# A change to a kernel

A Trainium2 kernel in raw Bass. Each change is traced through the code before it is run; then its result is given, and at the end why.

## The inputs

From the reference program:

~~~python
kernel_name = 'mk_gnn_preln_d2_gnn_r8_703ef8'
~~~

The reference program's inputs, by name, type and shape:

~~~text
x: float32 [6250, 256]
src: int32 [106250]
dst: int32 [106250]
edge_weight: float32 [106250]
L0_gnn_ln6_g: float32 [256]
L0_gnn_ln6_b: float32 [256]
L0_gnn_W6: float32 [256, 256]
L0_gnn_b6: float32 [256]
L0_gnn_ln7_g: float32 [256]
L0_gnn_ln7_b: float32 [256]
L0_gnn_W7: float32 [256, 256]
L0_gnn_b7: float32 [256]
L0_gnn_Wp: float32 [256, 256]
L0_gnn_bp: float32 [256]
L1_gnn_gat_W: float32 [256, 256]
L1_gnn_att_src: float32 [4, 64]
L1_gnn_att_dst: float32 [4, 64]
L1_gnn_gat_bias: float32 [256]
L1_gnn_prelu1_a: float32 [256]
L1_gnn_Wq: float32 [256, 256]
L1_gnn_bq: float32 [256]
L1_gnn_Wk: float32 [256, 256]
L1_gnn_bk: float32 [256]
L1_gnn_Wv: float32 [256, 256]
L1_gnn_bv: float32 [256]
L1_gnn_Wskip: float32 [256, 256]
L1_gnn_bskip: float32 [256]
L1_gnn_prelu2_a: float32 [256]
~~~

## The kernel

This version passes the check below. Parts that the changes do not touch are left out, as marked.

~~~python
from contextlib import ExitStack
import concourse.bass as bass
from concourse import mybir
F32 = mybir.dt.float32
I32 = mybir.dt.int32
I16 = mybir.dt.int16
ALU = mybir.AluOpType
ACT = mybir.ActivationFunctionType
P = 128
N = 6250
E = 106250
D = 256
# ... lines 13 to 18 left out
NT = -(-N // P)
NP = NT * P
NW = NP + P
ROW = 260
RW = D + 1
AGW = 264
AW = D + 3
SLOTS = P + 32
UW = 16
GW = UW * P
NGW = NC // UW
NBW = 4
# ... lines 31 to 48 left out
    def chain(self, ins):
        self.k += 1
        ins.then_inc(self.sem, 1)
        self.eng.wait_ge(self.sem, self.base + self.k)
        return ins
# ... lines 54 to 76 left out
def first_layer(nc, m, a):
    TB = 4
    NTB = NGW // TB
    B = 16
    A = SLOTS // B
    LB = 7
    NLB = NT // LB
    CW = D + 1
    LD, ST, KN = 16, 32, 10
    NH = NBW * UW
# ... lines 87 to 89 left out
    with ExitStack() as c:
        tag = "g1_"
        sb = lambda n, s, d=F32: c.enter_context(nc.sbuf_tensor(tag + n, s, d))
        sem = semaphores(nc, c, tag)
        psb = lambda n: c.enter_context(nc.psum_tensor(tag + n, [P, 512], F32))
# ... lines 95 to 100 left out
        a_, o1r, o2, w6r = sb("a", [P, D]), sb("o1", [P, RW]), sb("o2", [P, D]), sb("w6r", [P, 2, D])
        nb, lt = w6r[:, 0, :], w6r[:, 1, :]
        crep = o2[:].rearrange("p (k n) -> p k n", k=2)
        o1, td, base6 = o1r[:, 0:D], sb("td", [P, 1]), sb("base6", [P, D])
        st1, mv1, sd1, rd = sb("st1", [P, 6]), sb("mv1", [P, 2]), sb("sd1", [P, 1]), sb("rd", [P, 1])
        gcol, ccol, c6w = sb("gcol", [P, 2]), sb("ccol", [P, 2]), sb("c6w", [P, D])
# ... lines 107 to 109 left out
        hsum, hsq, hvar = sb("hsum", [P, NT]), sb("hsq", [P, NT]), sb("hvar", [P, NT])
        facs, rinv = sb("facs", [P, NT, 3]), sb("rinv", [P, NT])
        sums = m.gq[0:TB * A, 0:NTB * TB * B].rearrange("p (t g b) -> p t g b", t=NTB, g=TB)
        part, al = sb("part", [NGW, SLOTS]), sb("al", [NGW, 2 * P])
        d0c, d0k, d0m, shm, blk, eb = (sb("d0c", [NGW, 1], I32), sb("d0k", [NGW, 3], I32), sb("d0m", [NGW, 3]), sb("shm", [NGW, 4]),
                                       sb("blk", [NGW, 1]), sb("eb", [NGW, NT + 1]))
        degT, deg, pos, dis = sb("degT", [NT, P]), sb("deg", [P, NT]), sb("pos", [P, NT]), sb("dis", [P, NT])
        srI, srF, shF, sr16 = sb("srI", [P, 2, NH], I32), sb("srF", [P, NH]), sb("shF", [P, NH]), sb("sr16", [NH, P], I16)
# ... lines 118 to 120 left out
        nww, baw, xbw = sb("nww", [1, NGW + 1]), sb("baw", [1, NGW + 1]), sb("xbw", [1, NGW + 1])
        relz, wxx = sb("relz", [P, UW]), sb("wxx", [P, UW])
        zrow = sb("zrow", [P, 2, AGW])
        dstR, loF, hiF = m.lastE[:].bitcast(I32), sb("loF", [P, NC]), sb("hiF", [P, NC])
        lo = m.mk[:, 0:2 * UW * TB * B].rearrange("p (r n) -> p r n", r=2)
        hi = m.mk[:, 2 * UW * TB * B:2 * UW * TB * (A + B)].rearrange("p (r n) -> p r n", r=2)
# ... lines 127 to 133 stand in the diff
        psX, ps, psT, psO = (psb(n) for n in ("psX", "ps", "psT", "psO"))
        psZ = psO[:, 0:2 * NGW].rearrange("p (j g) -> p j g", j=2)
        psD = psT[:, 128:128 + NGW]
        s_x = [sem(f"x{j}") for j in range(NLB)]
        s_t1 = [sem(f"t1{j}") for j in range(NLB)]
        s_g = [[sem(f"gath{b}{q}") for q in range(UW // QW)] for b in range(NBW)]
        s_sl = [sem(f"sl{b}") for b in range(NBW)]
        (s_set, s_var, s_sd, s_nm, s_nrm, s_sqr, s_fac, s_fsd, s_dl, s_ld, s_si, s_w, s_w6, s_sr, s_srt, s_sr16, s_srow, s_v, s_d0,
         s_rel, s_rel2, s_lo, s_hi, s_mm, s_sums, s_wst, s_part, s_ct, s_rr, s_tab, s_xo, s_xm, s_xq, s_accz, s_acc, s_ast, s_dg,
         s_al, s_mm2, s_sq, s_dis, s_col, s_lh, s_lk, s_lr, s_fill, s_fw, s_fp, s_z, s_z1, s_fin) = (sem(n) for n in (
             "set", "var", "sd", "nm", "nrm", "sqr", "fac", "fsd", "dl", "ld", "si", "w", "w6", "sr", "srt", "sr16", "srow", "v", "d0",
             "rel", "rel2", "lo", "hi", "mm", "sums", "wst", "part", "ct", "rr", "tab", "xo", "xm", "xq", "accz", "acc", "ast", "dg",
             "al", "mm2", "sq", "dis", "col", "lh", "lk", "lr", "fill", "fw", "fp", "z", "z1", "fin"))
# ... lines 147 to 150 left out
        rows = lambda t_: t_[0:NP, :].rearrange("(t p) n -> p t n", p=P)
        batch = lambda j: slice(j * LB, j * LB + LB)
        WLOADS = ((m.w7, "W7T"), (m.wp, "WpT"), (m.wv, "Wv"), (m.wsk, "Wskip"))
        NWL = len(WLOADS) + len(m.ROWS) + 1
        turned_of = lambda b: (oh[:].rearrange("p u e -> p (u e)"), m.mk[:, 0:UW * P])[b % 2]
        @block.gpsimd
        def _(pool):
            nc.gpsimd.memset(m.ones[:], 1.0)
            nc.gpsimd.memset(m.eps[:], LN_EPS)
            nc.gpsimd.memset(m.ident[:], 0.0).then_inc(s_set, 1)
# ... lines 161 to 168 left out
            nc.gpsimd.memset(zrow[:], 0.0).then_inc(s_set, 1)
# ... lines 170 to 175 left out
            for g in range(NGW):
# ... lines 177 to 180 left out
                if g == NBW:
                    pool.wait_ge(s_col, 16)
# ... lines 183 to 187 left out
            for u in range(EARLY2):
                pool.indirect_dma_start(m.gathered(D)[:, 0, u, :], None, m.t2, IOA(ap=m.srcI[:, u:u + 1], axis=0)).then_inc(m.ahead2[u // QW], 16)
        @block.sync
        def _(sp):
            with nc.allow_non_contiguous_dma(reason="first destination of each group"):
                sp.dma_start(d0w[0:1, 0:NGW], a["ends"][0:1, :, 0]).then_inc(s_dl, 16)
                sp.dma_start(d0c[:], a["ends"][0:1, :, 0].rearrange("a g -> g a")).then_inc(s_dl, 16)
            for j in range(1, NLB, 2):
                sp.dma_start(h[:, batch(j), 0:D], rows(a["x"])[:, batch(j), :]).then_inc(s_x[j], 16)
                if j == 1:
                    sp.dma_start(dstR, a["dst_cols"]).then_inc(s_ld, 16)
                    sp.dma_start(m.wF[:, 0:NC], a["w_cols"]).then_inc(s_ld, 16)
            sp.dma_start(m.srcI[:], a["src_cols"]).then_inc(s_si, 16)
            sp.wait_ge(s_set, 2)
            sp.dma_start(m.t1[NP:NW, :], zrow[:, 0, 0:AW]).then_inc(s_z1, 16)
            with nc.allow_non_contiguous_dma(reason="two vectors as columns"):
# ... lines 204 to 237 stand in the diff
                    sp.dma_start(m.wsum.rearrange("(t g a b) -> g a t b", g=TB, a=A, b=B)[gi],
# ... lines 239 to 256 stand in the diff
                sp.wait_ge(s_own, n * LD + LD)
                hold(m, sp)
            def store(n, start):
                sp.wait_ge(s_res, n + 1)
                sp.wait_ge(s_st, n * ST + ST)
                hold(m, sp)
                sp.dma_start(m.x1[bass.ds(start, P), :], o1r[:]).then_inc(s_st, 16)
                sp.dma_start(m.t2[bass.ds(start, P), :], o2[:]).then_inc(s_st, 16)
# ... lines 265 to 283 left out
            sp.dma_start(m.t2[bass.ds(last, P), :], o2[:]).then_inc(s_fin, 16)
            sp.dma_start(m.x1[bass.ds(last, P), :], o1r[:]).then_inc(s_st, 16)
# ... lines 286 to 288 left out
            sp.wait_ge(s_z, 16 * 9)
        @block.vector
        def _(dve):
# ... lines 292 to 310 left out
            def table():
# ... lines 312 to 314 left out
                y.chain(nc.vector.tensor_scalar(d0h[:], d0w[0:1, 0:NGW], 5, None, ALU.arith_shift_right))
                nc.vector.tensor_copy(d0f[:, 0, :], d0w[0:1, 0:NGW])
                nc.vector.tensor_scalar(d0f[:, 1, :], d0h[:], 2.0, None, ALU.mult).then_inc(s_d0, 1)
                y.chain(nc.vector.memset(zero[:], 0.0))
                y.chain(nc.vector.tensor_tensor(spw[0:1, 0:NGW], d0w[0:1, 1:NGW + 1], d0w[0:1, 0:NGW], ALU.subtract))
# ... lines 320 to 325 stand in the diff
                y.chain(nc.vector.tensor_scalar(nww[0:1, 0:NGW], exw[:], 1.0, None, ALU.add))
                y.chain(nc.vector.tensor_tensor_scan(inw[:], nww[0:1, 0:NGW], zero[0:1, 0:NGW], 0.0, ALU.add, ALU.add))
                y.chain(nc.vector.memset(baw[0:1, 0:1], 0.0))
                y.chain(nc.vector.tensor_copy(baw[0:1, 1:NGW + 1], inw[:]))
                y.chain(nc.vector.tensor_tensor_scan(inw[:], exw[:], zero[0:1, 0:NGW], 0.0, ALU.add, ALU.add))
# ... lines 331 to 337 left out
                y.chain(nc.vector.tensor_tensor(cw[:, 1:NGW + 1, 3], d0w[0:1, 1:NGW + 1], rew[0:1, 1:NGW + 1], ALU.subtract))
# ... lines 339 to 342 left out
                y.chain(nc.vector.memset(m.wF[:, NC:NC + UW], 0.0))
            def shifts():
                dve.wait_ge(s_set, 2)
                nc.vector.tensor_scalar(m.steps[:], m.iota[:, 0:NT], float(P), None, ALU.mult)
                y.chain(nc.vector.tensor_scalar(m.first[:], m.iota[:, 0:NT], 0.0, None, ALU.is_equal))
                y.chain(nc.vector.memset(d0c[0:1, :], 0))
                y.chain(nc.vector.tensor_scalar(d0k[:, 0:1], d0c[:], 7, None, ALU.arith_shift_right))
                y.chain(nc.vector.tensor_scalar(d0k[:, 1:2], d0c[:], P - 1, None, ALU.bitwise_and))
                y.chain(nc.vector.tensor_scalar(d0k[:, 2:3], d0c[:], 31, None, ALU.bitwise_and))
                y.chain(nc.vector.tensor_scalar(d0k[:, 1:2], d0k[:, 1:2], 5, None, ALU.arith_shift_right))
                y.chain(nc.vector.tensor_copy(d0m[:], d0k[:]))
                nc.vector.tensor_scalar(shm[:], m.iota[0:NGW, 0:4], d0m[:, 1:2], None, ALU.is_equal)
                y.chain(nc.vector.tensor_scalar(blk[:], d0m[:, 0:1], 1.0, None, ALU.add))
                y.chain(nc.vector.tensor_scalar(eb[:], m.iota[0:NGW, 0:NT + 1], blk[:, 0:1], None, ALU.is_equal))
                dve.wait_ge(s_rel2, 1)
                nc.vector.tensor_scalar(m.rcolW[:, 0:NGW], psD, m.iotap[:, 0:1], None, ALU.is_equal)
            grp = lambda t_: t_.rearrange("p (g u) -> p g u", u=UW)
            wide = lambda j: psZ[:, j].unsqueeze(2).broadcast_to([P, NGW, UW])
            def places():
# ... lines 362 to 365 left out
            def halves():
# ... lines 367 to 369 left out
            def high():
                y.chain(nc.vector.tensor_copy(hiF[:], dstR))
                y.chain(nc.vector.tensor_tensor(grp(hiF[:]), grp(hiF[:]), wide(1), ALU.subtract))
            def own_sources():
# ... lines 374 to 378 left out
            def extra_windows():
                dve.wait_ge(s_accz, 1)
                hold(m, dve)
                dve.sem_inc(s_tab, 1)
                total, = load_wide(nc, m, dve, NGW, ("xb",))
                hold(m, dve)
                with dve.If(total > 0):
                    with dve.Fori(0, NGW) as g:
                        d0, nwin, xb = load_wide(nc, m, dve, g, ("d0", "nwin", "xb"))
                        hold(m, dve)
                        with dve.If(nwin > 1):
                            with dve.Fori(1, nwin) as i:
                                e1 = xb + i
                                nc.vector.tensor_copy(wxx[:], m.wF[:, bass.ds(g * UW, UW)])
                                nc.vector.tensor_scalar(relz[:], m.relW[:, bass.ds(g * UW, UW)], m.steps[:, bass.ds(i, 1)], None,
                                                        ALU.subtract).then_inc(s_xo, 1)
                                dve.wait_ge(s_xo, e1 * 2 - 1)
                                hold(m, dve)
                                for u in range(UW):
                                    last = nc.vector.tensor_scalar(oh[:, u, :], m.iota[:], relz[:, u:u + 1], None, ALU.is_equal)
                                last.then_inc(s_xo, 1)
                                dve.wait_ge(s_xm, e1)
                                hold(m, dve)
                                to = acc[0:1, bass.ds(window_start(nc, d0, i), P)]
                                nc.vector.tensor_tensor(to, to, psX[0:1, 0:P], ALU.add).then_inc(s_xq, 1)
                                dve.wait_ge(s_xq, e1)
# ... lines 405 to 411 stand in the diff
            for j in range(1, NLB):
                stats(j)
                between[j - 1]()
# ... lines 415 to 425 stand in the diff
                if t >= 2:
                    dve.wait_ge(s_mm, t - 1)
                y.k += 1
                nc.vector.tensor_tensor(four(hi[:, t % 2], A), upto(A), each(hiF[:], A), ALU.is_equal).then_inc(s_v, 1)
# ... lines 430 to 442 stand in the diff
                dve.wait_ge(s_t1[j], 16)
            dve.wait_ge(s_sqr, 4)
            for b in range(NBW):
# ... lines 446 to 456 stand in the diff
            for k in range(4):
                last = nc.vector.scalar_tensor_tensor(al[:, k * 32:k * 32 + SLOTS], part[:], shm[:, k:k + 1],
                                                      al[:, k * 32:k * 32 + SLOTS], ALU.mult, ALU.add)
# ... lines 460 to 470 stand in the diff
            nc.vector.tensor_scalar(deg[:], deg[:], 1e-30, None, ALU.max).then_inc(s_sq, 1)
            dve.wait_ge(s_fsd, 1)
            y.chain(nc.vector.reciprocal(rinv[:], facs[:, :, 0]))
            dve.wait_ge(s_sq, 2)
            y.chain(nc.vector.reciprocal(dis[:], dis[:]))
            y.chain(nc.vector.tensor_tensor(facs[:, :, 2], dis[:], pos[:], ALU.mult))
            nc.vector.tensor_tensor(facs[:, :, 1], facs[:, :, 2], rinv[:], ALU.mult).then_inc(s_dis, 1)
            for b in range(NBW):
                for i in range(4):
# ... lines 480 to 483 left out
                    nc.vector.tensor_tensor(pick[:, b % 2, us], hot[:, b, us].unsqueeze(2).broadcast_to([P, UB, 2, NT]),
                                            psW[:, i, 0:UB * 2 * NT].rearrange("p (u t v) -> p u v t", v=2, t=NT),
# ... lines 486 to 497 left out
            dve.wait_ge(s_w, 16 * NWL)
            dve.sem_inc(s_fp, 1)
            z = Tally(dve, s_chain)
            def spread(k, w, t, b, q):
# ... lines 502 to 505 left out
                nc.vector.tensor_tensor(wx[:, us], m.wF[:, bass.ds(k * UW + q * QW, QW)], G[:, b, us, QC], ALU.mult).then_inc(s_wx, 1)
                dve.wait_ge(s_wx, w * 4 + q + 1)
                hold(m, dve)
                for u in range(q * QW, q * QW + QW):
                    nc.vector.tensor_scalar(oh[:, u, :], m.iota[:], relx[:, u:u + 1], wx[:, u:u + 1],
                                            ALU.is_equal, ALU.mult).then_inc(s_oh, 1)
# ... lines 512 to 558 left out
        def _(pe):
            pe.wait_ge(s_set, 2)
            pe.wait_ge(s_d0, 1)
            nc.tensor.matmul(psO[:, 0:2 * NGW], m.ones[0:1, :], d0f[:].rearrange("a j g -> a (j g)"), start=True, stop=True).then_inc(s_rel, 1)
            pe.wait_ge(s_d0, 2)
            nc.tensor.matmul(psD, m.ones[0:1, :], rewf[0:1, 0:NGW], start=True, stop=True).then_inc(s_rel2, 1)
# ... lines 565 to 568 left out
            with pe.If(total > 0):
                with pe.Fori(0, NGW) as g:
                    nwin, xb = load_wide(nc, m, pe, g, ("nwin", "xb"))
                    hold(m, pe)
                    with pe.If(nwin > 1):
                        with pe.Fori(1, nwin) as i:
# ... lines 575 to 577 left out
                            for u in range(UW):
                                last = nc.tensor.matmul(psX[0:1, 0:P], wxx[:, u:u + 1], oh[:, u, :],
# ... lines 580 to 582 left out
            for c_ in range(NCH):
                n_ = min(P, NC - c_ * P)
                to = psX[0:n_, c_ * P:c_ * P + P] if c_ < 4 else ps[0:n_, (c_ - 4) * P:(c_ - 3) * P]
                last = nc.tensor.transpose(to, m.relW[:, c_ * P:c_ * P + n_], m.ident[:])
            last.then_inc(s_ct, 1)
            pe.wait_ge(s_sr, 1)
            nc.tensor.transpose(psT[0:NH, 0:P], srF[:], m.ident[:]).then_inc(s_srt, 1)
            for t in range(NTB):
                pe.wait_ge(s_lo, t + 1)
                pe.wait_ge(s_hi, t + 1)
                to = psW[0:TB * A, t // 8, t % 8 * TB * B:(t % 8 + 1) * TB * B]
                for u in range(UW):
# ... lines 595 to 600 stand in the diff
                last = nc.tensor.matmul(psT[:, 0:D], m.ones[:], m.w6[:, k, :], start=(k == 0), stop=(k == 1))
            last.then_inc(s_fp, 1)
            pe.wait_ge(s_rr, 1)
# ... lines 604 to 614 stand in the diff
                pe.wait_ge(s_lh, b + 1)
                for i in range(4):
                    if b > 0:
                        pe.wait_ge(s_lr, b * 4 - 3 + i)
                    for u in range(i * UB, i * UB + UB):
                        last = nc.tensor.matmul(psW[:, i, u % UB * 2 * NT:(u % UB + 1) * 2 * NT], turned_of(b)[:, u * P:u * P + P],
                                                facs[:, :, 0:2], start=True, stop=True)
                    last.then_inc(s_lk, 1)
            def node_turn(n):
                pe.wait_ge(s_add, n + 1)
                hold(m, pe)
                nc.tensor.transpose(psT[:, 0:P], a_[:, 0:P], m.ident[:])
                nc.tensor.transpose(psT[:, P:2 * P], a_[:, P:2 * P], m.ident[:]).then_inc(s_turn, 1)
            def node_multiply(n):
                pe.wait_ge(s_lt, n + 1)
                hold(m, pe)
                nc.tensor.matmul(psO[:, 0:D], lt[:, 0:P], m.w6[:, 0, :], start=True, stop=False)
                nc.tensor.matmul(psO[:, 0:D], lt[:, P:2 * P], m.w6[:, 1, :], start=False, stop=True).then_inc(s_prod, 1)
# ... lines 633 to 660 left out
        def _(act):
            for j in range(0, NLB, 2):
                act.dma_start(h[:, batch(j), 0:D], rows(a["x"])[:, batch(j), :]).then_inc(s_x[j], 16)
# ... lines 664 to 674 left out
            def squares(j):
                act.wait_ge(s_nrm, j + 1)
                act.wait_ge(s_t1[j], 16)
                for t in range(j * LB, j * LB + LB):
                    last = nc.scalar.activation(h[:, t, 0:D], h[:, t, 0:D], ACT.Square, accum_out=hsq[:, t:t + 1])
                last.then_inc(s_sqr, 1)
            deviation(0)
            for j in range(NLB):
                act.wait_ge(s_nm, j + 1)
                normalise(j, range(0, LB - 2))
                if j + 1 < NLB:
                    deviation(j + 1)
                normalise(j, range(LB - 2, LB)).then_inc(s_nrm, 1)
            act.wait_ge(s_ct, 1)
            whole, over = NC // P, NC % P
            nc.scalar.activation(rr[:, 0:4, :].rearrange("p c e -> p (c e)"), psX[:], ACT.Copy)
            nc.scalar.activation(rr[:, 4:whole, :].rearrange("p c e -> p (c e)"), ps[:, 0:(whole - 4) * P], ACT.Copy)
            nc.scalar.activation(rr[0:over, whole, :], ps[0:over, (whole - 4) * P:(whole - 3) * P], ACT.Copy).then_inc(s_rr, 1)
            act.wait_ge(s_srt, 1)
# ... lines 694 to 699 stand in the diff
            nc.scalar.activation(dis[:], deg[:], ACT.Sqrt).then_inc(s_sq, 1)
            def node(n):
                act.wait_ge(s_turn, n + 1)
                hold(m, act)
                nc.scalar.activation(lt, psT[:, 0:D], ACT.Copy).then_inc(s_lt, 1)
                act.wait_ge(s_var1, n + 1)
# ... lines 706 to 709 left out
            with act.Fori(0, NGW) as k:
                nwin, past = load_pack(nc, m, act, k)
                base = past + k
                with act.Fori(0, nwin) as i:
# ... lines 714 to 717 left out
                    nc.scalar.activation(stage[:], ps[:, 0:CW], ACT.Copy).then_inc(s_ev, 1)
# ... lines 719 to 721 left out
def second_layer(nc, m, a_in):
    tag = "g2_"
    table, resid = m.t2, m.x1
    bias = m.row("b7")
    LD, ST, KN = 48, 32, 5
    with ExitStack() as c:
        sb = lambda n, s, d=F32: c.enter_context(nc.sbuf_tensor(tag + n, s, d))
        sem = semaphores(nc, c, tag)
        psb = lambda n: c.enter_context(nc.psum_tensor(tag + n, [P, 512], F32))
# ... lines 731 to 738 left out
        lt, t3 = sb("lt", [P, 3, D]), sb("t3", [P, AGW])
        st, mv, sd, rd = sb("st", [P, 6]), sb("mv", [P, 2]), sb("sd", [P, 1]), sb("rd", [P, 1])
        ps, psT, psO, psP, psG = (psb(n) for n in ("ps", "psT", "psO", "psP", "psG"))
# ... lines 742 to 752 left out
        s_ew, s_w, s_d0, s_rel, s_seg, s_pw, s_mst, s_mask, s_fin = (sem(n) for n in ("ew", "w", "d0", "rel", "seg", "pw", "mst", "mask", "fin"))
        WLOADS = ((gw, "gat_W"), (gwT, "gat_WT"), (att, "att"), (wqT, "WqT"), (wkb, "WkTb"))
        block = c.enter_context(nc.Block())
        @block.gpsimd
        def _(pool):
# ... lines 758 to 767 left out
            for u in range(EARLY3):
                pool.indirect_dma_start(m.gathered(AGW)[:, 0, u, :], None, m.t3, IOA(ap=m.srcI[:, u:u + 1], axis=0)).then_inc(m.ahead3, 16)
        @block.sync
        def _(sp):
            def load(n, start):
                sp.dma_start(own[:], table[bass.ds(start, P), 0:D]).then_inc(s_own, 16)
# ... lines 774 to 777 left out
            def store(n, start):
# ... lines 779 to 781 left out
                sp.dma_start(m.xa[bass.ds(start, P), :], o2[:]).then_inc(s_st, 16)
                sp.dma_start(m.t3[bass.ds(start, P), :], t3[:]).then_inc(s_st, 16)
# ... lines 784 to 792 left out
            for t_, n in WLOADS:
                sp.dma_start(t_[:], a_in[n].rearrange("(k p) n -> p k n", p=P)).then_inc(s_w, 16)
            with nc.allow_non_contiguous_dma(reason="a column of biases"):
                sp.dma_start(bqc[:], a_in["bq"].rearrange("(k p) -> p k", p=P)).then_inc(s_w, 16)
# ... lines 797 to 810 left out
            sp.dma_start(m.t3[bass.ds(last, P), :], t3[:]).then_inc(s_fin, 16)
            sp.dma_start(m.xa[bass.ds(last, P), :], o2[:]).then_inc(s_st, 16)
# ... lines 813 to 817 left out
        def _(dve):
# ... lines 819 to 856 left out
            def spread(k, w, q):
                dve.wait_ge(s_ohu, w * UW + (q + 1) * QW)
                hold(m, dve)
                for u in range(q * QW, q * QW + QW):
                    nc.vector.tensor_scalar(oh[:, u, :], m.iota[:], relx[:, u:u + 1], wx[:, u:u + 1],
                                            ALU.is_equal, ALU.mult).then_inc(s_oh, 1)
            def node(n, between):
# ... lines 864 to 882 left out
                nc.vector.tensor_scalar(nb[:], o2[:], mv[:, 0:1], 0.0, ALU.subtract, ALU.max).then_inc(s_nrm, 1)
# ... lines 884 to 887 left out
            with dve.Fori(0, NGW) as k:
                nwin, past = load_pack(nc, m, dve, k)
                base = past + k
                with dve.Fori(0, nwin) as i:
# ... lines 892 to 898 left out
                    def between():
# ... lines 900 to 908 left out
        def _(pe):
            def products():
                pe.wait_ge(s_d0, 1)
                nc.tensor.matmul(psG[:, 0:NGW], m.ones[0:1, :], d0f[:], start=True, stop=True).then_inc(s_rel, 1)
                pe.wait_ge(s_w, 16 * (len(WLOADS) + 1))
# ... lines 914 to 926 left out
            def turn(n, src, ready, done):
# ... lines 928 to 930 left out
                nc.tensor.transpose(psT[:, P:2 * P], src[:, P:2 * P], m.ident[:]).then_inc(done, 1)
# ... lines 932 to 949 left out
            between = {0: (0, 1), 4: (2,), 8: (3,), 12: (4,)}
# ... lines 951 to 981 left out
        def _(act):
            def evict(n, r, ready, done):
                act.wait_ge(ready, n + 1)
                hold(m, act)
                nc.scalar.activation(lt[:, r, :], psT[:, 0:D], ACT.Copy).then_inc(done, 1)
# ... lines 987 to 993 left out
            def result(n):
# ... lines 995 to 998 left out
                nc.scalar.activation(t3[:], psG[:, 0:AGW], ACT.Copy, scale=rd[:, 0:1]).then_inc(s_res, 1)
            act.wait_ge(s_zero, 1)
            act.sem_inc(s_ev, 1)
            with act.Fori(0, NGW) as k:
                nwin, past = load_pack(nc, m, act, k)
                base = past + k
                with act.Fori(0, nwin) as i:
# ... lines 1006 to 1009 left out
                    nc.scalar.activation(stage[:], ps[:, 0:D], ACT.Copy).then_inc(s_ev, 1)
# ... lines 1011 to 1015 left out
def gat_layer(nc, m):
# ... lines 1017 to 1020 left out
    with ExitStack() as c:
        sb = lambda n, s, d=F32: c.enter_context(nc.sbuf_tensor(tag + n, s, d))
        sem = semaphores(nc, c, tag)
        psb = lambda n, s: c.enter_context(nc.psum_tensor(tag + n, s, F32))
# ... lines 1025 to 1033 left out
        v, v2, t4, lt, q_ = sb("v", [P, D]), sb("v2", [P, D]), sb("t4r", [P, RW]), sb("lt", [P, 2, P]), sb("q", [P, RW])
        skip = sb("skip", [P, D])
        mx, ls, m2, ab, sm, rs = (sb(n, [P, H]) for n in ("mx", "ls", "m2", "ab", "sm", "rs"))
        psA, psP, ps, psN, psO, psR = (psb("psA", [P, 512]), psb("psP", [P, 512]), psb("ps", [P, 512]), psb("psN", [P, 512]),
                                       psb("psO", [P, 512]), psb("psR", [P, 512]))
        psW, psK = psb("psW", [P, 512]), psb("psK", [P, 512])
# ... lines 1040 to 1072 left out
        def _(pool):
# ... lines 1074 to 1086 left out
            for u in range(EARLY4):
                pool.indirect_dma_start(m.gathered(RW)[:, 0, u, :], None, m.t4, IOA(ap=m.srcI[:, u:u + 1], axis=0)).then_inc(m.ahead4[u // QW], 16)
        @block.sync
        def _(sp):
            def load(start):
                sp.dma_start(rec[:], m.t3[bass.ds(start, P), :]).then_inc(s_own, 16)
            def store_rows(n, start):
# ... lines 1094 to 1096 left out
                sp.dma_start(m.t4[bass.ds(start, P), :], t4[:]).then_inc(s_st4, 16)
            def store(n, start):
# ... lines 1099 to 1101 left out
                sp.dma_start(m.qk[bass.ds(start, P), :], q_[:]).then_inc(s_st, 16)
                sp.dma_start(m.sk[bass.ds(start, P), :], skip[:]).then_inc(s_st, 16)
# ... lines 1104 to 1109 left out
            def places(k, b):
                sp.dma_start(relb[:, b % 2, :], m.relrow[bass.ds(k * (UW * P), UW * P)].partition_broadcast(P)).then_inc(s_rb[b % 2], 16)
            def window(k, r):
                d0, = load_wide(nc, m, sp, k, ("d0",))
                sp.dma_start(win[:, r, :], m.t3[bass.ds(d0, P), ROW:AGW]).then_inc(s_win[r], 16)
            def row_masks(k, r):
                sp.dma_start(mkr[:, r, :], m.rmask[bass.ds(k * (3 * (P + 1)), 3 * (P + 1))].partition_broadcast(H)).then_inc(s_mk[r], 16)
            def body(k, kq, kh, b, past):
# ... lines 1118 to 1127 left out
                if logits:
                    d0, = load_wide(nc, m, sp, k, ("d0",))
                    nwin, xb = load_pack(nc, m, sp, k)
                    with sp.If(nwin > 1):
                        with sp.Fori(1, nwin) as i:
                            sp.wait_ge(s_xpa, xb + i)
                            hold(m, sp)
                            sp.dma_start(winx[:], m.t3[bass.ds(window_start(nc, d0, i), P), ROW:AGW]).then_inc(s_xwin, 16)
# ... lines 1136 to 1160 left out
            sp.dma_start(m.t4[bass.ds(last, P), :], t4[:]).then_inc(s_fin, 16)
# ... lines 1162 to 1166 left out
        def _(dve):
            y = Tally(dve, s_node)
            def one_hot(k, b, q):
# ... lines 1170 to 1173 left out
                nc.vector.tensor_tensor(oh[:, b % 2, us, :], m.iota[:].unsqueeze(1).broadcast_to([P, QW, P]),
                                        relx[:, us].unsqueeze(2).broadcast_to([P, QW, P]), ALU.is_equal).then_inc(s_oh, 1)
            def turned_hot(b, value, q):
                dve.wait_ge(s_rb[b % 2], value)
                hold(m, dve)
                nc.vector.tensor_scalar(ohT[:, q * QW:q * QW + QW, :].rearrange("p u e -> p (u e)"),
                                        relb[:, b % 2, q * QW * P:(q + 1) * QW * P], m.iotap[:, 0:1], None,
                                        ALU.is_equal).then_inc(s_hT, 1)
            def extra_turned(b, i, fill):
                nc.vector.tensor_scalar(ohT[:].rearrange("p u e -> p (u e)"), relb[:, b % 2, :], m.steps[:, bass.ds(i, 1)],
                                        m.iotap[:, 0:1], ALU.subtract, ALU.is_equal).then_inc(s_xoh, 1)
                dve.wait_ge(s_xoh, fill + 1)
                hold(m, dve)
            def extra_hot(k, i, fill, ch):
                nc.vector.tensor_scalar(relz[:], cols(m.relW, k), m.steps[:, bass.ds(i, 1)], None, ALU.subtract).then_inc(s_xch, 1)
# ... lines 1189 to 1195 left out
            def node_maxima(n):
# ... lines 1197 to 1200 left out
                sums, mine = hv(stage[:, 0:ROW]), hv(rec[:, 0:ROW])
                y.k += 1
                nc.vector.tensor_tensor(ls[:], mine[:, :, HC], rec[:, ROW:AGW], ALU.add).then_inc(s_node, 1)
# ... lines 1204 to 1209 left out
                nc.vector.tensor_tensor(e[:, 1], ls[:], m2[:], ALU.subtract).then_inc(s_ex, 1)
            def node_factors(n):
                y.at(n * KN + 5)
                sums = hv(stage[:, 0:ROW])
# ... lines 1214 to 1219 left out
            def node_rows(n):
                y.at(n * KN + 8)
                sums = hv(stage[:, 0:ROW])
# ... lines 1223 to 1232 left out
            def node_prelu(n):
                dve.wait_ge(s_st4, n * 16 + 16)
                hold(m, dve)
                nc.vector.scalar_tensor_tensor(t4[:, 0:D], v[:], 0.0, m.row("prelu1"), ALU.min, ALU.mult).then_inc(s_x1, 1)
                dve.wait_ge(s_x1, n * 2 + 1)
                hold(m, dve)
                nc.vector.scalar_tensor_tensor(t4[:, 0:D], v[:], 0.0, t4[:, 0:D], ALU.max, ALU.add).then_inc(s_x1, 1)
# ... lines 1240 to 1272 left out
            def body(k, kq, kh, b, past):
# ... lines 1274 to 1276 left out
                nwin1, xb1, n1 = 1, 0, 0
                if agg:
                    nwin1, xb1 = past or load_pack(nc, m, dve, k - 1)
                    n1 = xb1 + (k - 1)
# ... lines 1281 to 1311 left out
                if agg:
                    dve.wait_ge(s_pf, k)
                    dve.wait_ge(s_ev, n1 + 1)
# ... lines 1315 to 1339 left out
                if logits:
# ... lines 1341 to 1357 left out
                    nc.vector.tensor_tensor(z[:, :, UW], psB[:, 0], M[:, :, 0], ALU.subtract).then_inc(s_z, 1)
# ... lines 1359 to 1387 left out
        def _(pe):
# ... lines 1389 to 1407 left out
            def node_multiply(n):
# ... lines 1409 to 1415 left out
                nc.tensor.matmul(psK[:, 0:D], m.ones[0:1, :], m.bsk[:], start=False, stop=True).then_inc(s_prod, 1)
            def body(k, kq, kh, b, past):
# ... lines 1418 to 1420 left out
                nwin1, xb1, n1 = 1, 0, 0
                if agg:
                    nwin1, xb1 = past or load_pack(nc, m, pe, k - 1)
                    n1 = xb1 + (k - 1)
                def add(q):
                    if q == 0:
                        pe.wait_ge(s_ev, n1 + 1)
# ... lines 1428 to 1438 left out
                if agg:
                    pe.wait_ge(s_exp, k)
                    hold(m, pe)
                    nc.tensor.matmul(psF, m.ones[0:1, :], pf[:], start=True, stop=True).then_inc(s_pf, 1)
# ... lines 1443 to 1458 left out
                if logits:
# ... lines 1460 to 1462 left out
                    nc.tensor.transpose(psR[0:H, P:2 * P], W[:, :, UW - 1], m.ident[:]).then_inc(s_rt, 1)
# ... lines 1464 to 1466 left out
                if logits:
# ... lines 1468 to 1470 left out
                    nc.tensor.transpose(psB[:, 1], Out[:], m.ident[0:H, 0:H]).then_inc(s_bt, 1)
# ... lines 1472 to 1479 left out
                if agg:
                    with pe.If(nwin1 > 1):
                        with pe.Fori(1, nwin1) as i:
                            pe.wait_ge(s_ev, n1 + i + 1)
# ... lines 1484 to 1498 left out
        def _(act):
# ... lines 1500 to 1528 left out
            def body(k, kq, kh, b, past):
                logits, agg, lead = parts(k)
                nwin1, xb1, n1 = 1, 0, 0
                if agg:
                    nwin1, xb1 = past or load_pack(nc, m, act, k - 1)
                    n1 = xb1 + (k - 1)
# ... lines 1535 to 1593 left out
def transformer_layer(nc, m):
# ... lines 1595 to 1597 left out
    with ExitStack() as c:
        sb = lambda n, s, d=F32: c.enter_context(nc.sbuf_tensor(tag + n, s, d))
        sem = semaphores(nc, c, tag)
        psb = lambda n, s: c.enter_context(nc.psum_tensor(tag + n, s, F32))
# ... lines 1602 to 1611 left out
        skip, xa, an, lt, base_ = sb("skip", [P, D]), sb("xa", [P, D]), sb("an", [P, RW]), sb("lt", [P, 2, P]), sb("base", [P, D])
        v, o, rs = sb("v", [P, D]), sb("o", [P, D]), sb("rs", [P, 1])
        psA, ps, psN, psO, psR = (psb("psA", [P, 2, 512]), psb("ps", [P, 2, 512]), psb("psN", [P, 512]),
                                   psb("psO", [P, 512]), psb("psR", [P, 512]))
# ... lines 1616 to 1659 left out
        def _(sp):
# ... lines 1661 to 1676 left out
            def places(k, b):
# ... lines 1678 to 2111 left out
def build(nc, a, out):
    with ExitStack() as c:
        sb = lambda n, s, d=F32: c.enter_context(nc.sbuf_tensor(n, s, d))
        m = Shared()
        m.ROWS = ("b6", "g7", "c7", "b7", "bp", "gat_bias", "prelu1", "prelu2", "bv")
        m.ident, m.ones, m.iota = sb("ident", [P, P]), sb("ones", [P, P]), sb("iota", [P, P])
        m.iotap, m.eps = sb("iotap", [P, 1]), sb("eps", [P, 1])
        m.srcI, m.relW = sb("srcI", [P, NC], I32), sb("relW", [P, NC + UW])
        m.mk = sb("mk", [P, 2 * NGW * 2 * UW])
# ... lines 2121 to 2127 left out
        m.bsk = sb("bsk", [1, D])
        m.rows = sb("rows", [P, len(m.ROWS), D])
# ... lines 2130 to 2132 left out
        m.xa, m.t2, m.sk = (dram(n, (NW, D)) for n in ("xa", "t2", "sk"))
        m.t1, m.x1 = dram("t1", (NW, AW)), dram("x1", (NW, RW))
        m.wsum, m.degd = dram("wsum", (NGW * SLOTS,)), dram("degd", (NP,))
        m.t3, m.t4, m.qk = dram("t3", (NW, AGW)), dram("t4", (NW, RW)), dram("qk", (NW, RW))
        m.rmask = dram("rmask", (NGW * 3 * (P + 1),))
        m.srow = nc.dram_tensor("srow", (NBW * UW * P,), I16, kind="Internal").ap()
# ... lines 2139 to 2146 left out
            m.w6, m.w7, m.wp = (sb(n, [P, 2, D]) for n in ("w6", "w7", "wp"))
# ... lines 2148 to 2167 left out
    after = per(dst[2:], UW - 1).copy()
# ... lines 2169 to 2190 left out
~~~

## The check

Each version is built for the chip and then run in the instruction-level simulator with its race detector on. The run must end, and the outputs must be finite and agree with the reference within bounds. A version can fail by a data race, a semaphore race, a deadlock, NaN or inf, wrong values, a read of memory that it has not written, or a refusal by the build. The simulator fills memory that was never written with NaN and refuses most reads of bytes that still belong to an earlier tile.

## Change 1, to the kernel above

~~~diff
--- before.py
+++ after.py
@@ -127,7 +127,7 @@
         rr = sb("rr", [P, NCH, P], I16)
         with ExitStack() as rows_only:
             h = rows_only.enter_context(nc.sbuf_tensor(tag + "h", [P, NT, AW], F32))
-        srow = sb("srow", [P, 2, UW * P], I16)
+        srow = sb("srow", [P, NBW, UW * P], I16)
         hot = sb("hot", [P, NBW, UW, NT])
         pick = sb("pick", [P, 2, UW, 2, NT])
         psW = c.enter_context(nc.psum_tensor(tag + "psW", [P, 4, 512], F32))
@@ -204,34 +204,39 @@
                 for t_, n in ((gcol, "g6"), (ccol, "c6")):
                     sp.dma_start(t_[:], a[n].rearrange("(k p) -> p k", p=P)).then_inc(s_w6, 16)
             sp.dma_start(w6r[:], a["W6T"].rearrange("(k p) n -> p k n", p=P)).then_inc(s_w6, 16)
+            def weights(n0, n1):
+                for k, n in list(enumerate(m.ROWS))[n0:n1]:
+                    sp.dma_start(m.rows[:, k, :], a[n].partition_broadcast(P)).then_inc(s_w, 16)
+            def matrices():
+                for t_, n in WLOADS:
+                    sp.dma_start(t_[:], a[n].rearrange("(k p) n -> p k n", p=P)).then_inc(s_w, 16)
+                sp.dma_start(m.bsk[:], a["bskip"].rearrange("(a n) -> a n", a=1)).then_inc(s_w, 16)
+            def zero_rows(tables):
+                for t_, n in tables:
+                    sp.dma_start(t_[NP - P:NW, :].rearrange("(k p) n -> p k n", p=P), zrow[:, :, 0:n]).then_inc(s_z, 16)
+            meanwhile = (lambda: weights(0, 5), lambda: weights(5, len(m.ROWS)), matrices,
+                         lambda: zero_rows(((m.t2, D), (m.x1, RW), (m.t3, AGW), (m.xa, D))),
+                         lambda: zero_rows(((m.sk, D), (m.t4, RW), (m.qk, RW))))
             def rows_store(j):
                 sp.wait_ge(s_nrm, j + 1)
                 sp.dma_start(rows(m.t1)[:, batch(j), :], h[:, batch(j), :]).then_inc(s_t1[j], 16)
             for j in range(NLB):
+                if j < len(meanwhile):
+                    meanwhile[j]()
                 rows_store(j)
                 if j == 4:
                     sp.wait_ge(s_acc, 1)
                     sp.dma_start(m.degd.rearrange("(a n) -> a n", a=1), acc[0:1, 0:NP]).then_inc(s_ast, 16)
-                    sp.wait_ge(s_sr16, 1)
-                    sp.dma_start(m.srow.rearrange("(q e) -> q e", e=P), sr16[:]).then_inc(s_srow, 16)
+            sp.wait_ge(s_sr16, 1)
+            sp.dma_start(m.srow.rearrange("(q e) -> q e", e=P), sr16[:]).then_inc(s_srow, 16)
             sp.wait_ge(s_ast, 16)
             sp.dma_start(degT[:], m.degd.rearrange("(t n) -> t n", n=P)).then_inc(s_dg, 16)
-            for k, n in enumerate(m.ROWS):
-                sp.dma_start(m.rows[:, k, :], a[n].partition_broadcast(P)).then_inc(s_w, 16)
-            for t_, n in WLOADS:
-                sp.dma_start(t_[:], a[n].rearrange("(k p) n -> p k n", p=P)).then_inc(s_w, 16)
-            sp.dma_start(m.bsk[:], a["bskip"].rearrange("(a n) -> a n", a=1)).then_inc(s_w, 16)
-            def sources(b):
-                sp.dma_start(srow[:, b % 2, :], m.srow[b * UW * P:(b + 1) * UW * P].partition_broadcast(P)).then_inc(s_sl[b], 16)
             sp.wait_ge(s_srow, 16)
-            for j in range(2):
+            for j in range(4):
                 sp.wait_ge(s_t1[j], 16)
-            sp.wait_ge(s_sqr, 2)
-            sources(0)
-            sources(1)
-            for t_, n in ((m.t2, D), (m.x1, RW)):
-                sp.dma_start(t_[NP - P:NW, :].rearrange("(k p) n -> p k n", p=P), zrow[:, :, 0:n]).then_inc(s_z, 16)
-            sp.wait_ge(s_z, 16 * 2)
+            sp.wait_ge(s_sqr, 4)
+            for b in range(NBW):
+                sp.dma_start(srow[:, b, :], m.srow[b * UW * P:(b + 1) * UW * P].partition_broadcast(P)).then_inc(s_sl[b], 16)
             sp.wait_ge(s_sums, 2)
             with nc.allow_non_contiguous_dma(reason="the blocks of a group's own rows and columns"):
                 for gi in range(TB):
@@ -239,18 +244,14 @@
                                  sums[gi * A:gi * A + A, :, gi, :]).then_inc(s_wst, 16)
             sp.wait_ge(s_wst, 16 * TB)
             sp.dma_start(part[:], m.wsum.rearrange("(g n) -> g n", n=SLOTS)).then_inc(s_part, 16)
+            sp.wait_ge(s_dis, 1)
+            with nc.allow_non_contiguous_dma(reason="three columns of the table"):
+                sp.dma_start(rows(m.t1)[:, :, D:AW], facs[:]).then_inc(s_col, 16)
             sp.wait_ge(s_rr, 1)
             places = m.relrow.rearrange("(c w e) -> w c e", w=P, e=P)
             sp.dma_start(places[:, 0:NC // P, :], rr[:, 0:NC // P, :]).then_inc(s_z, 16)
             sp.dma_start(places[0:NC % P, NC // P, :], rr[0:NC % P, NC // P, :]).then_inc(s_z, 16)
-            sp.wait_ge(s_dis, 1)
-            with nc.allow_non_contiguous_dma(reason="three columns of the table"):
-                sp.dma_start(rows(m.t1)[:, :, D:AW], facs[:]).then_inc(s_col, 16)
-            for b in range(2, NBW):
-                sp.wait_ge(s_lh, b - 1)
-                sources(b)
-            for t_, n in ((m.t3, AGW), (m.xa, D), (m.sk, D), (m.t4, RW), (m.qk, RW)):
-                sp.dma_start(t_[NP - P:NW, :].rearrange("(k p) n -> p k n", p=P), zrow[:, :, 0:n]).then_inc(s_z, 16)
+            sp.wait_ge(s_z, 16 * 7)
             sp.wait_ge(s_col, 16)
             def load(n, start):
                 sp.dma_start(own[:], m.t1[bass.ds(start, P), :]).then_inc(s_own, 16)
@@ -320,6 +321,7 @@
                 y.chain(nc.vector.tensor_scalar(rew[0:1, 1:NGW + 1], spw[0:1, 0:NGW], P - 1, None, ALU.bitwise_and))
                 y.chain(nc.vector.memset(rew[0:1, 0:1], -1))
                 nc.vector.tensor_copy(rewf[:], rew[:]).then_inc(s_d0, 1)
+            def more_table():
                 y.chain(nc.vector.tensor_scalar(spw[0:1, 0:NGW], spw[0:1, 0:NGW], 7, None, ALU.arith_shift_right))
                 y.chain(nc.vector.tensor_copy(exw[:], spw[0:1, 0:NGW]))
                 y.chain(nc.vector.memset(nww[:], 1.0))
@@ -405,7 +407,10 @@
                                 hold(m, dve)
                 dve.sem_inc(s_acc, 1)
             lo_int = hiF[:].bitcast(I32)
-            between = (places, halves, high, shifts, extra_windows, own_sources)
+            def rest():
+                shifts()
+                extra_windows()
+            between = (places, halves, high, more_table, rest, own_sources)
             table()
             stats(0)
             factors(0)
@@ -415,11 +420,6 @@
                 factors(j)
             dve.wait_ge(s_set, 2)
             four = lambda t_, n: t_.rearrange("p (u g n) -> p u g n", u=UW, g=TB)
-            def sums_out(half):
-                n0, n1 = ((0, 8), (8, NTB))[half]
-                dve.wait_ge(s_mm, n1)
-                nc.vector.tensor_copy(sums[:, n0:n1].rearrange("p t g b -> p (t g b)"),
-                                      psW[0:TB * A, half, 0:(n1 - n0) * TB * B]).then_inc(s_sums, 1)
             for t in range(NTB):
                 each = lambda t_, n: t_[:, t * TB * UW:(t + 1) * TB * UW].rearrange("p (g u) -> p u g", u=UW).unsqueeze(3).broadcast_to([P, UW, TB, n])
                 upto = lambda n: m.iota[:, 0:n].unsqueeze(1).unsqueeze(1).broadcast_to([P, UW, TB, n])
@@ -430,13 +430,11 @@
                 nc.vector.tensor_tensor(four(lo[:, t % 2], B), upto(B), each(loF[:], B), ALU.is_equal).then_inc(s_lo, 1)
                 dve.wait_ge(s_v, y.base + y.k)
                 nc.vector.tensor_tensor(four(hi[:, t % 2], A), four(hi[:, t % 2], A), each(m.wF[:, 0:NC], A), ALU.mult).then_inc(s_hi, 1)
-            sums_out(0)
-            sums_out(1)
             def turned_sources(b):
                 dve.wait_ge(s_sl[b], 16)
                 if b >= 2:
                     dve.wait_ge(s_lk, (b - 1) * 4)
-                nc.vector.tensor_scalar(turned_of(b), srow[:, b % 2, :], m.iotap[:, 0:1], None, ALU.is_equal).then_inc(s_lh, 1)
+                nc.vector.tensor_scalar(turned_of(b), srow[:, b, :], m.iotap[:, 0:1], None, ALU.is_equal).then_inc(s_lh, 1)
             turned_sources(0)
             turned_sources(1)
             for j in range(NLB):
@@ -446,11 +444,11 @@
                 last = nc.vector.tensor_tensor(hot[:, b], m.iota[:, 0:NT].unsqueeze(1).broadcast_to([P, UW, NT]),
                                                shF[:, b * UW:b * UW + UW].unsqueeze(2).broadcast_to([P, UW, NT]), ALU.is_equal)
             y.chain(last)
-            dve.wait_ge(s_w6, 16 * 3)
-            for k in range(2):
-                nc.vector.tensor_scalar(m.w6[:, k, :], w6r[:, k, :], gcol[:, k:k + 1], None, ALU.mult)
-                last = nc.vector.tensor_scalar(crep[:, k, :], m.ones[:], ccol[:, k:k + 1], None, ALU.mult)
-            last.then_inc(s_fw, 1)
+            dve.wait_ge(s_sqr, NLB)
+            nc.vector.tensor_scalar(hsq[:], hsq[:], 1.0 / D, None, ALU.mult)
+            y.chain(nc.vector.tensor_scalar(hsum[:], hsum[:], 1.0 / D, None, ALU.mult))
+            y.chain(nc.vector.tensor_tensor(hsum[:], hsum[:], hsum[:], ALU.mult))
+            nc.vector.tensor_tensor(hvar[:], hsq[:], hsum[:], ALU.subtract).then_inc(s_fac, 1)
             dve.wait_ge(s_part, 16)
             y.chain(nc.vector.scalar_tensor_tensor(part[:, P:SLOTS], m.iota[0:NGW, 0:SLOTS - P], d0m[:, 2:3], part[:, P:SLOTS],
                                                    ALU.is_lt, ALU.mult))
@@ -460,11 +458,11 @@
                 if k < 3:
                     y.chain(last)
             last.then_inc(s_al, 1)
-            dve.wait_ge(s_sqr, NLB)
-            nc.vector.tensor_scalar(hsq[:], hsq[:], 1.0 / D, None, ALU.mult)
-            y.chain(nc.vector.tensor_scalar(hsum[:], hsum[:], 1.0 / D, None, ALU.mult))
-            y.chain(nc.vector.tensor_tensor(hsum[:], hsum[:], hsum[:], ALU.mult))
-            nc.vector.tensor_tensor(hvar[:], hsq[:], hsum[:], ALU.subtract).then_inc(s_fac, 1)
+            dve.wait_ge(s_w6, 16 * 3)
+            for k in range(2):
+                nc.vector.tensor_scalar(m.w6[:, k, :], w6r[:, k, :], gcol[:, k:k + 1], None, ALU.mult)
+                last = nc.vector.tensor_scalar(crep[:, k, :], m.ones[:], ccol[:, k:k + 1], None, ALU.mult)
+            last.then_inc(s_fw, 1)
             dve.wait_ge(s_mm2, 1)
             y.chain(nc.vector.tensor_scalar(deg[:], psO[:, 0:NT], 1.0, None, ALU.add))
             y.chain(nc.vector.tensor_scalar(pos[:], deg[:], 0.0, None, ALU.is_gt))
@@ -595,6 +593,14 @@
                     last = nc.tensor.matmul(to, hi[:, t % 2, u * TB * A:(u + 1) * TB * A],
                                             lo[:, t % 2, u * TB * B:(u + 1) * TB * B], start=(u == 0), stop=(u == UW - 1))
                 last.then_inc(s_mm, 1)
+            pe.wait_ge(s_rr, 1)
+            for j in range(5):
+                nc.tensor.matmul(psX[:], m.ident[:], m.wF[:, 0:512], start=True, stop=True)
+            pe.wait_ge(s_dg, 16)
+            pe.wait_ge(s_al, 1)
+            nc.tensor.matmul(psO[:, 0:NT], degT[:], m.ident[0:NT, 0:NT], start=True, stop=False)
+            nc.tensor.matmul(psO[:, 0:NT], al[:, 0:P], eb[:, 1:NT + 1], start=False, stop=False)
+            nc.tensor.matmul(psO[:, 0:NT], al[:, P:2 * P], eb[:, 0:NT], start=False, stop=True).then_inc(s_mm2, 1)
             pe.wait_ge(s_fw, 1)
             pe.wait_ge(s_sr16, 1)
             for k in range(2):
@@ -604,11 +610,6 @@
             for k in range(2):
                 last = nc.tensor.matmul(psX[:, 0:D], crep[:, k, :], w6r[:, k, :], start=(k == 0), stop=(k == 1))
             last.then_inc(s_fp, 1)
-            pe.wait_ge(s_dg, 16)
-            pe.wait_ge(s_al, 1)
-            nc.tensor.matmul(psO[:, 0:NT], degT[:], m.ident[0:NT, 0:NT], start=True, stop=False)
-            nc.tensor.matmul(psO[:, 0:NT], al[:, 0:P], eb[:, 1:NT + 1], start=False, stop=False)
-            nc.tensor.matmul(psO[:, 0:NT], al[:, P:2 * P], eb[:, 0:NT], start=False, stop=True).then_inc(s_mm2, 1)
             pe.wait_ge(s_dis, 1)
             pe.wait_ge(s_sums, 2)
             for b in range(NBW):
@@ -694,6 +695,10 @@
             nc.scalar.activation(sr16[:], psT[0:NH, 0:P], ACT.Copy).then_inc(s_sr16, 1)
             for j in range(NLB):
                 squares(j)
+            for half, (n0, n1) in enumerate(((0, 8), (8, NTB))):
+                act.wait_ge(s_mm, n1)
+                nc.scalar.activation(sums[:, n0:n1].rearrange("p t g b -> p (t g b)"),
+                                     psW[0:TB * A, half, 0:(n1 - n0) * TB * B], ACT.Copy).then_inc(s_sums, 1)
             act.wait_ge(s_fac, 1)
             nc.scalar.activation(facs[:, :, 0], hvar[:], ACT.Sqrt, bias=m.eps[:, 0:1]).then_inc(s_fsd, 1)
             act.wait_ge(s_sq, 1)
~~~

### Trace

1. Hunks in order.
- srow grows from `[P, 2, UW * P]` to `[P, NBW, UW * P]` I16, in the space h gave back.
- SP: row, matrix and zero-row loads move into the s_t1 loop (s_w, s_z). The srow store leaves the j == 4 branch. All four source loads follow `s_sqr` 4. The facs store precedes the relrow stores. `wait_ge(s_z, 16 * 7)` is new.
- DVE: table splits into table and more_table. shifts joins extra_windows in rest. sums_out goes. turned_sources reads `srow[:, b, :]`. The variance block moves before s_part, and the w6/crep block moves after s_al.
- PE: five matmuls into psX are added, and the degree matmuls into psO move, before s_fw.
- ACT: copies psW banks 0 and 1 into sums (s_sums).

2. Does the larger srow touch live h rows? NT = 49, AW = 259, so one batch of 7 blocks is 7 × 259 × 4 = 7252 bytes. srow is 4 × 2048 × 2 = 16384 bytes, over batches 0 to 2. hot is 4 × 16 × 49 × 4 = 12544 bytes, ending at 28928. Four batches end at 29008. SP waits for s_t1[0..3] and `s_sqr` 4 before writing srow. DVE waits for every s_t1 and for `s_sqr` 4 before hot. pick ends at 41472, below h's 50764, and is written after `wait_ge(s_sqr, NLB)`. These lines cover the bytes.

3. SP loop and progress. Trip j = 0 loads five rows and then waits s_nrm 1. Trip 4 zeroes the last three tables, stores batch 4 and waits s_acc. DVE reaches extra_windows inside rest after stats(5), and its printed waits s_set 2, s_rel2 and s_accz do not need batch 5 or 6 stored. Trip 6 stores the last batch. Only then does SP wait s_sr16, which comes from own_sources after stats(6), PE's transpose and ACT's copy. ACT then runs squares on s_t1[0..6], already issued. No cycle shows here. zrow is read after `sp.wait_ge(s_set, 2)`.

4. table split. rewf is still written before `s_d0`'s second increment, so PE's psD product is fed. more_table runs at j = 4, rest at j = 5, both before `dve.sem_inc(s_tab, 1)` in extra_windows. The start of PE's matching part is left out, but that printed increment still follows the table's writes on DVE. The memset of `m.wF[:, NC:NC + UW]` touches columns after the loaded ones.

5. Removed sums_out: which waits left DVE with it? `dve.wait_ge(s_mm, n1)` for n1 = 8 and n1 = NTB. The copy itself moved to ACT, where `act.wait_ge(s_mm, n1)` guards the psW read, so the copy is right. The DVE waits also stood before `turned_sources(0)` and `turned_sources(1)`.

6. What does turned_sources write? `turned_of = lambda b: (oh[:]..., m.mk[:, 0:UW * P])[b % 2]`. For b = 1 that is m.mk columns 0 to 2047. lo is `m.mk[:, 0:2 * UW * TB * B]` = 2 × 16 × 4 × 16 = 2048 columns. So b = 1 overwrites both lo slots exactly, and PE reads them as `lo[:, t % 2, ...]` in the matmuls that increment s_mm.

7. Which DVE wait still orders those reads? In the group loop, `if t >= 2: dve.wait_ge(s_mm, t - 1)`. Trip 2 waits 1, trip 7 waits 6, and the last trip t = NTB - 1 waits NTB - 2. That proves matmuls of t = 0 to NTB - 3 done. The sets for NTB - 2 and NTB - 1, one in each slot, are not covered. DVE then increments s_lo and s_hi for the last trip, which is what lets PE begin its last 16 matmuls.

8. Does another wait close it? turned_sources(1) waits only for `s_sl[1]`; the s_lk wait is for b >= 2. s_sl[1] follows SP's s_srow, s_t1[0..3] and `s_sqr` 4. s_sqr comes from ACT's squares, which wait s_nrm and s_t1 and precede ACT's new s_mm waits. s_srow follows sr16, which PE feeds before its t loop. SP's own `wait_ge(s_sums, 2)` comes after the source loads. None of these follows s_mm NTB. turned_sources(0) writes oh and adds no wait on PE. The DVE write of m.mk[:, 0:2048] is therefore unordered with PE's reads of lo for the last two trips. The engines run in parallel with only semaphores between them, as the Trainium skill's architecture overview states, so this is a write-after-read race.

9. Is b = 0 also exposed? oh was last read by the extra-window matmuls, and `dve.wait_ge(s_xm, e1)` covers those. That buffer is clear.

10. PE's moved matmuls. psX was read by ACT up to s_rr, and PE waits for s_rr before the five fillers. m.wF[:, 0:512] is loaded and unchanged by the tail memset. The psO product waits s_dg and s_al; DVE reaches s_al after s_sqr NLB and s_part. ACT reaches s_sums 2 before waiting s_fac, so s_part can arrive. No cycle. crep and w6 still precede s_fw, which PE waits for.

11. psW: ACT reads bank 0 once s_mm is 8 while PE writes bank 1 for t >= 8; different banks. The later source products wait `s_sums` 2.

12. s_z. Seven zero-row DMAs increment s_z, then the two relrow DMAs also increment s_z, and only then does SP wait 16 * 7. Nine increments of 16 are issued on s_z before that wait. The Trainium skill's DMA page says completion is not FIFO per issuing engine and that DMAs sharing a semaphore can fill each other's count. The old code waited 16 * 2 with exactly two issued.

13. Weighing. One fault stands: the unordered m.mk overwrite. The overwrite is met at the source masks right after the group loop; the s_z wait comes after s_dis, much later. The missing order exists on every schedule because the only s_mm NTB wait before that write went away with sums_out. The forecast is that the race detector reports DVE's write of the turned mask against PE's read of lo.

Verdict before the run: it fails with a data race (chance of passing: 4 in 100).

### Result

The version failed with a data race.

~~~text
RaceCondition: Single-core race (core 0)
WRITE(mk) without proper synchronization with prior op READ(mk) which is PE instruction #187, but this WRITE is only synchronized with PE instructions through #186.
Prior Instruction I-4574 :  PE Matmult wait:S[g1_hi]>=12 out=[dt.float32@g1_psW_set+704:[[2048, 40], [1, 64]]] in=[dt.float32@mk_set+1024:[[3328, 128], [1, 64]], dt.float32@mk_set+2688:[[3328, 128], [1, 40]]] start_tensor_calc=True stop_tensor_calc=False tile_size=(128, 64) tile_position=(0, 0) 
Current Instruction I-3332 : DVE TensorScalarPtr wait:S[g1_sl1]>=16 out=[dt.float32@mk_set:[[3328, 128], [1, 2048]]] in=[dt.int16@g1_srow_set+2048:[[8192, 128], [1, 2048]], dt.float32@iotap_set:[[1, 128], [1, 1]]] op0=AluOpType.is_equal reverse0=False op1=AluOpType.bypass reverse1=False apply_transpose=False is_tensor_scalar_addr=False is_scalar_tensor_tensor=False is_tensor_tensor_scan=False negate_second_output=False  update:S[g1_lh]++1
~~~

## Trying a fix

Steps 6 to 8 found it: I-3332 is `turned_sources(1)` writing m.mk, and I-4574 is trip 11 (`g1_hi` >= 12) reading `lo` at mk+1024. DVE needs `s_mm` at NTB before that write. Step 12's `s_z` wait is moved to where only seven increments are issued.

~~~diff
--- before.py
+++ after.py
@@ -248,9 +248,9 @@
             with nc.allow_non_contiguous_dma(reason="three columns of the table"):
                 sp.dma_start(rows(m.t1)[:, :, D:AW], facs[:]).then_inc(s_col, 16)
+            sp.wait_ge(s_z, 16 * 7)
             sp.wait_ge(s_rr, 1)
             places = m.relrow.rearrange("(c w e) -> w c e", w=P, e=P)
             sp.dma_start(places[:, 0:NC // P, :], rr[:, 0:NC // P, :]).then_inc(s_z, 16)
             sp.dma_start(places[0:NC % P, NC // P, :], rr[0:NC % P, NC // P, :]).then_inc(s_z, 16)
-            sp.wait_ge(s_z, 16 * 7)
             sp.wait_ge(s_col, 16)
             def load(n, start):
@@ -437,4 +437,5 @@
                 nc.vector.tensor_scalar(turned_of(b), srow[:, b, :], m.iotap[:, 0:1], None, ALU.is_equal).then_inc(s_lh, 1)
             turned_sources(0)
+            dve.wait_ge(s_mm, NTB)
             turned_sources(1)
             for j in range(NLB):
~~~

The DVE wait puts the b = 1 mask after every read of `lo`, and PE can reach NTB because the last `s_lo` and `s_hi` increments precede it. The moved SP wait counts exactly seven zero-row stores, with both relrow increments ordered after it; the final count of nine stays. No cycle is added. The remaining risk is an order in left-out lines that the moved loads or copies relied on. Chance of passing: 84 in 100.

The patched version passed the check.

The run confirms that the patched version passes; it was not run on a chip. The wait on `s_mm` cures the overwrite and leaves `turned_sources(0)` free to overlap PE's last groups. The moved `s_z` wait stands before both relrow stores. The pass alone does not show a need for the `s_z` hunk.

## Why change 1 failed

Engines are ordered only by semaphores, as the Trainium skill's architecture overview has it. Before the change, `sums_out(1)` held DVE until all groups were multiplied, and only then came the source masks; moving the copy to ACT took that protection off DVE. On a chip PE could stream mask values in place of `lo` and spoil `sums`; that is not run.

The trace in hindsight. The forecast was right. Steps 5 to 8 decided it: the removed `s_mm` wait, the exact overlap of the turned mask with both slots of `lo`, and cover only to NTB - 3.

Step 12's `s_z` wait was not reached by the failing run, whose message names only `mk`. The patched version puts that wait before the relrow stores, so both are ordered after it.

The pass does settle for the checker that the srow overlay, the SP order and PE's moved matmuls are accepted. Step 4 rested partly on left-out lines: the start of PE's matching part.

To carry over. When a copy moves to another engine, list the waits that leave with it. For each buffer that the old engine touches next, or that another engine touches on its signal, including aliases such as `turned_of` over `lo`, check that a remaining chain of waits covers every conflicting access still outstanding. Here those were PE's reads in the last two trips, because the loop's own wait for two slots never covers them.
